# A change to a kernel

A Trainium2 kernel in raw Bass. Each change is traced through the code before it is run; then its result is given, and at the end why.

## The inputs

The reference program's inputs, by name, type and shape:

~~~text
x: float32 [6250, 64]
src: int32 [206250]
dst: int32 [206250]
edge_attr_16: float32 [206250, 16]
edge_attr_32: float32 [206250, 32]
L0_gnn_W1: float32 [80, 64]
L0_gnn_b1: float32 [64]
L0_gnn_Wres: float32 [64, 64]
L0_gnn_bres: float32 [64]
L1_gnn_Wq0: float32 [64, 64]
L1_gnn_bq0: float32 [64]
L1_gnn_Wk0: float32 [64, 64]
L1_gnn_bk0: float32 [64]
L1_gnn_Wv0: float32 [64, 64]
L1_gnn_bv0: float32 [64]
L1_gnn_We0: float32 [32, 64]
L1_gnn_Ws0: float32 [64, 64]
L1_gnn_bs0: float32 [64]
L1_gnn_Wq1: float32 [64, 64]
L1_gnn_bq1: float32 [64]
L1_gnn_Wk1: float32 [64, 64]
L1_gnn_bk1: float32 [64]
L1_gnn_Wv1: float32 [64, 64]
L1_gnn_bv1: float32 [64]
L1_gnn_We1: float32 [32, 64]
L1_gnn_Ws1: float32 [64, 64]
L1_gnn_bs1: float32 [64]
L1_gnn_Wq2: float32 [64, 64]
L1_gnn_bq2: float32 [64]
L1_gnn_Wk2: float32 [64, 64]
L1_gnn_bk2: float32 [64]
L1_gnn_Wv2: float32 [64, 64]
L1_gnn_bv2: float32 [64]
L1_gnn_We2: float32 [32, 64]
L1_gnn_Ws2: float32 [64, 64]
L1_gnn_bs2: float32 [64]
L1_gnn_prelu_a: float32 []
~~~

## The kernel

This version passes the check below. Parts that the changes do not touch are left out, as marked.

~~~python
import numpy as np
from contextlib import ExitStack
import concourse.bass as bass
from concourse import mybir
F32 = mybir.dt.float32
I32 = mybir.dt.int32
BF16 = mybir.dt.bfloat16
ALU = mybir.AluOpType
ACT = mybir.ActivationFunctionType
AX = mybir.AxisListType
BIG = 2.0 ** 99
EPS = 1e-5
T = 8
BE = 128 * T
BIAS = 6
W = 64
SL = 4
class Sizes:
    def __init__(self, n, e):
        self.n = n
        self.e = e
        self.blocks = -(-e // BE)
        self.blocks += self.blocks % 2
        self.tiles = -(-(n + 1 + W) // 128)
        self.nc = self.tiles * 128
        self.idle = n + 1
        self.peel = (self.blocks - 3) % 3
        self.smax = W + self.blocks + -(-(n + 1) // W) + 3 + 3
        assert self.idle + W <= self.nc and self.smax <= 512
class At:
    def __init__(self, i, c):
        self.i, self.c = i, c
    def __add__(self, d):
        return At(self.i, self.c + d)
    def __sub__(self, d):
        return At(self.i, self.c - d)
    @property
    def slot(self):
        return self.c % 3
    def times(self, k, add):
        return self.i * k + (self.c // 3 * k + add)
    def value(self):
        return self.i * 3 + self.c
def gnn_program(nc, z, a):
    ctx = ExitStack()
    with ctx:
        build(nc, z, a, ctx)
def build(nc, z, a, ctx):
    B, NCOL, NT, SM = z.blocks, z.nc, z.tiles, z.smax
    N = z.n
    def sb(name, shape, dt=F32):
        return ctx.enter_context(nc.sbuf_tensor(name, shape, dt))
    def pb(name, shape, dt=F32):
        return ctx.enter_context(nc.psum_tensor(name, shape, dt))
    def sem(name):
        return ctx.enter_context(nc.semaphore(name))
    XR = sb("XR", [128, NT, 64])
    WK = sb("WK", [128, NT, 64])
    hT = sb("hT", [65, NCOL])
    acc = sb("acc", [66, NCOL])
    SQ = sb("SQ", [128, NT, 64])
# ... lines 62 to 93 left out
    G = [sb(f"G{u}", [128, T, 128]) for u in range(3)]
# ... lines 95 to 98 left out
    O = [sb(f"O{u}", [128, T, W]) for u in range(3)]
    Ob = [sb(f"Ob{u}", [128, T, 2, W], BF16) for u in range(3)]
    OTs = [sb(f"OTs{u}", [128, T, 128], BF16) for u in range(3)]
    kj = sb("kj", [128, T, 64])
    vj = [sb(f"vj{u}", [128, T, 64]) for u in range(3)]
    vals = [sb(f"vals{u}", [128, T, 66]) for u in range(3)]
    al = [sb(f"al{u}", [128, 2 * T]) for u in range(3)]
    tb = [sb(f"tb{u}", [16, 128]) for u in range(3)]
    flg = [sb(f"flg{u}", [16, 128]) for u in range(3)]
    Fs = sb("Fs", [16, 128])
    fw = [sb(f"fw{u}", [128, T, 8], BF16) for u in range(3)]
    cont = [sb(f"cont{u}", [128, 1]) for u in range(3)]
    cr = sb("cr", [128, 8], BF16)
    fm = sb("fm", [128, T, 2])
    onb = sb("onb", [1, W], BF16)
    cb = sb("cb", [1, 2, 4 * (T + 1)], BF16)
    lm = [sb(f"lm{u}", [128, T]) for u in range(3)]
    X = sb("X", [W, 2, T + 1])
    Mm = sb("Mm", [W, 2])
    Mb = sb("Mb", [W, 8], BF16)
    d1 = sb("d1", [128, T, 2])
    df = sb("df", [W, 2])
    fb = sb("fb", [W, 66])
    dd = sb("dd", [128, T, 2])
# ... lines 123 to 133 left out
    def dram(name, shape, dt=F32):
        return nc.dram_tensor(name, shape, dt, kind="Internal").ap()
    PT = dram("PT", [NCOL, 192], BF16)
    KV = [dram(f"KV{l}", [NCOL, 128]) for l in range(3)]
    QT = [dram(f"QT{l}", [NCOL, 192], BF16) for l in range(3)]
    def place(names):
        return {n: k + 1 for k, n in enumerate(names)}
    def row(v, m):
        return v.rearrange("(a m) -> a m", a=1) if m else v
# ... lines 143 to 147 left out
    NWL = 4 + T + 3 * (6 + 4 + 2) + 1
    W_ALL = 16 * NWL
    HB = B // 2
    pSV = place(["bd16", "bd32", "cmb", "idb", "iof", "flf", "span", "shift", "zero", "one", "windows",
                 "windows1", "scan", "delta", "step", "step0", "pcol", "f0", "cmp0", "dlh0", "cmp1", "dlh1",
                 "base", "base1", "over", "base2", "tbase", "tblock", "n0", "n1", "n2", "ntr", "me0", "onb",
                 "cb", "cbh0", "cbh1"] + [f"flg{u}" for u in range(3)] + [f"one{u}" for u in range(3)])
    pSP = place(["t0", "d0", "t1", "d1", "f0", "s0", "s1", "g0", "g1"])
    pSG = place(["ident0", "cmat0", "e00", "ones", "ident", "cmat", "e0", "iota", "hone", "acc"])
    idle = float(z.idle)
# ... lines 158 to 175 left out
    def scalar_setup(e):
        e.dma_start(fl[:, 0, :], a["dst_first"]).then_inc(s_fl, 16)
        e.dma_start(fl[:, 1, :], a["dst_last"]).then_inc(s_fl, 16)
# ... lines 179 to 195 left out
    def vector_setup(e):
# ... lines 197 to 259 left out
        for u in range(3):
            e.memset(flg[u][:, :], 0.0).then_inc(su_V, 1)
            e.memset(vals[u][:, :, 64:66], 1.0).then_inc(su_V, 1)
    def tensor_setup(e):
        e.wait_ge(su_V, pSV["step0"])
# ... lines 265 to 278 left out
    NG = -(-NT // 4)
    tiles_of = [min(4, NT - 4 * c) for c in range(NG)]
    PART = 4
# ... lines 282 to 284 left out
    def node_phase(name, kind, l, H, weights, lhs_n, kv, qt):
        own = {k: sem(f"{name}_{k}") for k in "VPAG"}
        norm = kind in ("first", "mean")
        folds = kind != "first"
        tables = kind != "last"
        rows = 64 + H
        func = ACT.Relu if norm else ACT.Copy
# ... lines 292 to 310 left out
        for n, (fo, co, ta) in enumerate(rounds):
# ... lines 312 to 323 left out
            for c in ta:
                oP += [("mm", c, j) for j in range(tiles_of[c])]
                oA += [("ev", c, h) for h in range(0, tiles_of[c], 2)] + [("hi", c)]
                oV += [(o, c) for o in ("rr", "mi", "lo")]
            if tables and not norm:
                for c in co:
                    oP += [("tr", c, j) for j in range(tiles_of[c])]
                    oA += [("col", c)]
        pV, pP, pA, pG_ = place(oV), place(oP), place(oA), place(oG)
        def end_P(what, c):
            return pP[what, c, tiles_of[c] - 1]
        def round_of(c):
            return next(n for n, r in enumerate(rounds) if c in r[0])
        def cells(c):
            return slice(4 * c, 4 * c + tiles_of[c])
        def tensor(e, ready):
            for s, v in ready:
                e.wait_ge(s, v)
            for n, (fo, co, ta) in enumerate(rounds):
# ... lines 343 to 348 left out
                for c in ta:
                    rows_P(e, c)
                if tables and not norm:
                    for c in co:
                        columns_P(e, c)
# ... lines 354 to 366 left out
        def columns_P(e, c):
            if norm:
                e.wait_ge(own["V"], pV["nrm", round_of(c)])
            else:
                e.wait_ge(own["V"], pV[end_V, c])
            if c:
                e.wait_ge(own["A"], pA["col", c - 1])
            for j in range(tiles_of[c]):
                e.transpose(pE[2][0:64, 128 * j:128 * j + 128], WK[:, 4 * c + j, :],
                            ident[:, :]).then_inc(own["P"], 1)
        def rows_P(e, c):
            e.wait_ge(own["A"], pA["col", c])
            for h in range(0, tiles_of[c], 2):
                if c:
                    e.wait_ge(own["A"], pA["ev", c - 1, h])
                for j in range(min(2, tiles_of[c] - h)):
                    e.matmul(pE[h // 2][:, lhs_n * j:lhs_n * j + lhs_n],
                             hT[:, 512 * c + 128 * (h + j):512 * c + 128 * (h + j) + 128],
                             weights, start=True, stop=True).then_inc(own["P"], 1)
        def scalar(e, ready):
            for s, v in ready:
                e.wait_ge(s, v)
            for n, (fo, co, ta) in enumerate(rounds):
# ... lines 390 to 396 left out
                for c in ta:
                    rows_A(e, c)
                if tables and not norm:
                    for c in co:
                        columns_A(e, c)
        def columns_A(e, c):
            e.wait_ge(own["P"], end_P("tr", c))
            e.activation(hT[0:64, 512 * c:512 * c + 128 * tiles_of[c]],
                         pE[2][0:64, 0:128 * tiles_of[c]], func).then_inc(own["A"], 1)
# ... lines 406 to 420 left out
        def sync(e):
            for c in range(NG):
                g = c % SL
                cover = slice(512 * c, 512 * c + 128 * tiles_of[c])
                if kv is not None:
                    e.wait_ge(own["A"], pA["hi", c] - 1)
                    e.dma_start(kv[cover, :].rearrange("(t p) c -> p t c", p=128),
                                stg[:, g, 0:tiles_of[c], 0:128]).then_inc(s_t[g], 16)
                e.wait_ge(own["V"], pV["lo", c])
                e.dma_start(qt[cover, :].rearrange("(t p) c -> p t c", p=128),
                            stq[:, g, 0:tiles_of[c], :]).then_inc(s_t[g], 16)
        def pool(e):
            for c in range(NG):
                e.wait_ge(own["P"], end_P("ftr", c))
                e.memset(acc[:, 512 * c:512 * c + 128 * tiles_of[c]], 0.0).then_inc(own["G"], 1)
        def vector(e, ready):
            for s, v in ready:
                e.wait_ge(s, v)
            for n, (fo, co, ta) in enumerate(rounds):
                if folds:
                    for c in fo:
                        fold_V_ops(e, c)
                if norm and fo:
                    norm_V_ops(e, n, fo)
                for c in ta:
                    rows_V(e, c)
        def fold_V_ops(e, c):
            m, u = tiles_of[c], c % 2
            ra, rb = (pS, pG)[u], (pQ, pY)[u]
            pr = ra[:, 0:rows * m].rearrange("p (t c) -> p t c", c=rows)
            den = dn[:, u, 0:m, 0:H]
            val, tmp, xr = WK[:, cells(c), :], SQ[:, cells(c), :], XR[:, cells(c), :]
            skip = rb[:, 0:64 * m].rearrange("p (t c) -> p t c", c=64)
            e.wait_ge(own["P"], end_P("fmm", c))
            e.tensor_scalar(den, pr[:, :, 64:64 + H], 1.0 if kind == "mean" else 1e-16, None,
                            ALU.max if kind == "mean" else ALU.add).then_inc(own["V"], 1)
            e.wait_ge(own["V"], pV["den", c])
            e.reciprocal(den, den).then_inc(own["V"], 1)
            e.wait_ge(own["V"], pV["rcp", c])
            e.tensor_tensor(
                tmp.rearrange("p t (h c) -> p t h c", h=H), pr[:, :, 0:64].rearrange("p t (h c) -> p t h c", h=H),
                den.unsqueeze(3).to_broadcast([128, m, H, 64 // H]), ALU.mult).then_inc(own["V"], 1)
            e.wait_ge(own["V"], pV["avg", c])
            e.tensor_tensor(val, tmp, skip, ALU.add).then_inc(own["V"], 1)
            e.wait_ge(own["V"], pV["val", c])
            if kind == "mean":
                e.scalar_tensor_tensor(xr, val, 0.0, xr, ALU.max, ALU.add).then_inc(own["V"], 1)
            elif kind == "last":
                e.tensor_tensor(xr, xr, val, ALU.add).then_inc(own["V"], 1)
            else:
                e.tensor_scalar(tmp, val, 0.0, pra[:, 0:1], ALU.min, ALU.mult).then_inc(own["V"], 1)
                e.wait_ge(own["V"], pV["neg", c])
                e.scalar_tensor_tensor(val, val, 0.0, tmp, ALU.max, ALU.add).then_inc(own["V"], 1)
        def norm_V_ops(e, n, fo):
            ts = slice(4 * fo[0], min(4 * fo[-1] + 4, NT))
            wide = [st[:, k, ts].unsqueeze(2).to_broadcast([128, ts.stop - ts.start, 64]) for k in range(4)]
            if folds:
                e.wait_ge(own["V"], pV[end_V, fo[-1]])
            e.tensor_reduce(st[:, 0, ts], XR[:, ts, :], AX.X, ALU.add).then_inc(own["V"], 1)
            e.wait_ge(own["V"], pV["sum", n])
            e.tensor_scalar(st[:, 0, ts], st[:, 0, ts], 1.0 / 64, None, ALU.mult).then_inc(own["V"], 1)
            e.wait_ge(own["V"], pV["mean", n])
            e.tensor_tensor(WK[:, ts, :], XR[:, ts, :], wide[0], ALU.subtract).then_inc(own["V"], 1)
            e.wait_ge(own["V"], pV["cen", n])
            e.tensor_tensor(SQ[:, ts, :], WK[:, ts, :], WK[:, ts, :], ALU.mult).then_inc(own["V"], 1)
            e.wait_ge(own["V"], pV["sq", n])
            e.tensor_reduce(st[:, 1, ts], SQ[:, ts, :], AX.X, ALU.add).then_inc(own["V"], 1)
            e.wait_ge(own["V"], pV["ssq", n])
            e.tensor_scalar(st[:, 1, ts], st[:, 1, ts], 1.0 / 64, EPS, ALU.mult, ALU.add).then_inc(own["V"], 1)
            e.wait_ge(own["A"], pA["std", n])
            e.reciprocal(st[:, 3, ts], st[:, 2, ts]).then_inc(own["V"], 1)
            e.wait_ge(own["V"], pV["rstd", n])
            e.tensor_tensor(WK[:, ts, :], WK[:, ts, :], wide[3], ALU.mult).then_inc(own["V"], 1)
        def rows_V(e, c):
            g, m4 = c % SL, tiles_of[c]
            src = stg[:, g, 0:m4, lhs_n - 64:lhs_n]
            hi, lo, mi = (stq[:, g, 0:m4, 64 * k:64 * k + 64] for k in range(3))
            rr = rq[:, g, 0:m4, :]
            e.wait_ge(own["A"], pA["hi", c])
            e.tensor_tensor(rr, src, hi, ALU.subtract).then_inc(own["V"], 1)
            e.wait_ge(own["V"], pV["rr", c])
            e.tensor_copy(mi, rr).then_inc(own["V"], 1)
            e.wait_ge(own["V"], pV["mi", c])
            e.tensor_tensor(lo, rr, mi, ALU.subtract).then_inc(own["V"], 1)
        done = {k: (own[k], len(o)) for k, o in zip("VPAG", (oV, oP, oA, oG))}
        part_end = [pV[end_V, c1 - 1] if folds else 0 for c0, c1 in parts]
        return dict(V=vector, P=tensor, A=scalar, G=pool, S=sync, done=done, tables=list(zip(s_t, stored)),
                    parts=[(own["V"], v) for v in part_end])
    spare = sem("spare")
    def edge_pass(name, kind, l, heads, qtab, kvtab, eat):
        H, C = heads, 64 // heads
        scale = 1.0 / float(np.sqrt(np.float32(C)))
        att = kind == "att"
        AR = 64 + H
        if att:
            order = {
                "V": ["B fhi", "B fm", "B flo", "B cr", "A kj", "B X", "B Mhi", "B Mm", "B Mlo",
                      "B df", "A vj", "B d1", "B d", "Z cont", "Z last", "B vals", "A prod", "A alpha",
                      "A flag", "C facc", "C acc", "A scan", "Z O"],
                "P": ["B Fb", "B Mc"] + [f"B Mf{j}" for j in range(T)] + [f"B Mn{j}" for j in range(T)]
                     + [f"B Mf{T}", f"B Mn{T}"] + [f"A OT{m}" for m in range(T)]
                     + [f"B Me{j}" for j in range(T)] + ["C fac"] + [f"C agg{j}" for j in range(4)]
                     + [f"A q{j}" for j in range(2 * T)] + [f"C agg{j}" for j in range(4, T)]
                     + ["Z e0", "A aT", "Z e1"],
                "A": ["A tb", "A OTs", "B w", "B fb", "B fbw", "Z lb", "Z Ob"],
            }
        else:
            order = {
                "V": ["Z O", "C acc"],
                "P": ["A e0"] + [f"B agg{j}" for j in range(T)] + [f"A q{j}" for j in range(2 * T)]
                     + [f"Z OT{m}" for m in range(T)],
                "A": ["Z Ob", "A relu", "Z OTs"],
            }
        lead = {"Z": 2, "A": 1, "B": 0, "C": -1}
        prog = {k: sem(f"{name}_{k}") for k in "VPA"}
        s_i = [sem(f"{name}_i{u}") for u in range(3)]
        s_e = [sem(f"{name}_e{u}") for u in range(3)]
        s_l = [sem(f"{name}_l{u}") for u in range(3)]
        s_g = [sem(f"{name}_g{u}") for u in range(3)]
        stage = {k: {o[2:]: o[0] for o in order[k]} for k in order}
        pos = {k: {o[2:]: n for n, o in enumerate(order[k])} for k in order}
        K = {k: len(order[k]) for k in order}
        NL = 4 if att else 2
        def val(k, o, s):
            t4 = s + (BIAS - lead[stage[k][o]])
            return t4.times(3 * K[k], 0) + (t4.c % 3) * K[k] + pos[k][o] + 1
        def after(e, k, o, s):
            e.wait_ge(prog[k], val(k, o, s))
        def hold(e):
            e.sem_inc(spare, 1)
        def ge16(e, sems, per, s):
            e.wait_ge(sems[s.slot], s.times(16 * per, 16 * per))
        def v_O(e, s):
            u = s.slot
            ge16(e, s_i, 1, s)
            after(e, "P", "agg7", s - 3)
            return e.scalar_tensor_tensor(
                O[u][:, :, :], sdn[u][:, T:2 * T].unsqueeze(2).to_broadcast([128, T, W]),
                bf[:, bass.ds(s.value(), 1)],
                iof[:, 0:W].unsqueeze(1).to_broadcast([128, T, W]), ALU.subtract, ALU.is_equal)
        def v_last(e, s):
            u = s.slot
            ge16(e, s_i, 1, s)
            return e.tensor_tensor(lm[u][:, :], sdn[u][:, T:2 * T], sdn[u][:, 2 * T:3 * T], ALU.not_equal)
        def v_cont(e, s):
            u, before = s.slot, (s - 1).slot
            if isinstance(s.i, int) and s.i == 0 and s.c == 0:
                return e.memset(cont[u][:, :], 0.0)
            ge16(e, s_i, 1, s - 1)
            return e.tensor_scalar(cont[u][:, :], sdn[before][:, 2 * T - 1:2 * T],
                                   bf[:, bass.ds(s.value(), 1)], None, ALU.is_equal)
        def v_kj(e, s):
            u = s.slot
            ge16(e, s_g, T, s)
            after(e, "P", "e1", s)
            after(e, "V", "alpha", s - 1)
            return e.tensor_tensor(kj[:, :, :], G[u][:, :, 0:64],
                                   pE[u][:, :].rearrange("p (j c) -> p j c", c=64), ALU.add)
        def v_vj(e, s):
            u = s.slot
            return e.tensor_tensor(vj[u][:, :, :], G[u][:, :, 64:128],
                                   pE[u][:, :].rearrange("p (j c) -> p j c", c=64), ALU.add)
        def v_prod(e, s):
            after(e, "V", "kj", s)
            after(e, "P", "q15", s)
            return e.tensor_tensor(kj[:, :, :], kj[:, :, :], pQ[:, :].rearrange("p (j c) -> p j c", c=64), ALU.mult)
        def v_alpha(e, s):
            u = s.slot
            after(e, "V", "prod", s)
            return e.tensor_reduce(al[u][:, 0:H * T].rearrange("p (h j) -> p j h", h=H),
                                   kj[:, :, :].rearrange("p j (h c) -> p j h c", h=H), AX.X, ALU.add)
        def v_flag(e, s):
            u = s.slot
            after(e, "A", "tb", s)
            return e.tensor_tensor(flg[u][0:H * T, 1:128], tb[u][0:H * T, 0:127], tb[u][0:H * T, 1:128],
                                   ALU.subtract)
        def v_scan(e, s):
            u = s.slot
            after(e, "V", "flag", s)
            after(e, "P", "aT", s)
            return e.tensor_tensor_scan(Fs[0:H * T, :], flg[u][0:H * T, :], pAT[0:H * T, :], -BIG, ALU.add, ALU.max)
        def masked(e, s, out):
            return e.tensor_tensor(out, pFb[:, 0:H * T].rearrange("p (h j) -> p j h", h=H),
                                   lm[s.slot][:, :].unsqueeze(2).to_broadcast([128, T, H]), ALU.mult)
        def v_fhi(e, s):
            after(e, "P", "Fb", s)
            after(e, "V", "last", s)
            after(e, "P", f"Mn{T}", s - 3)
            return masked(e, s, fw[s.slot][:, :, 0:H])
        def v_fm(e, s):
            return masked(e, s, fm[:, :, 0:H])
        def v_flo(e, s):
            u = s.slot
            after(e, "V", "fm", s)
            return e.tensor_tensor(fw[u][:, :, H:2 * H], fm[:, :, 0:H], fw[u][:, :, 0:H], ALU.subtract)
        pmn = pMn[:, 0:(T + 1) * 2 * H].rearrange("p (j h) -> p j h", h=2 * H)
        pme = pMe[:, 0:T * 3 * H].rearrange("p (j h) -> p j h", h=3 * H)
        def v_cr(e, s):
            u = s.slot
            after(e, "V", "cont", s)
            return e.tensor_scalar(cr[:, 0:3 * H], pme[:, T - 1, :], cont[u][:, 0:1], None, ALU.mult)
        def v_X(e, s):
            after(e, "P", f"Mn{T}", s)
            return e.tensor_reduce(X[:, 0:H, :], pmn.rearrange("p j (k h) -> p h j k", h=H), AX.X, ALU.add)
        def v_Mhi(e, s):
            after(e, "V", "X", s)
            return e.tensor_reduce(Mb[:, 0:H], X[:, 0:H, :], AX.X, ALU.max)
        def v_Mm(e, s):
            return e.tensor_reduce(Mm[:, 0:H], X[:, 0:H, :], AX.X, ALU.max)
        def v_Mlo(e, s):
            after(e, "V", "Mm", s)
            return e.tensor_tensor(Mb[:, H:2 * H], Mm[:, 0:H], Mb[:, 0:H], ALU.subtract)
        def v_df(e, s):
            after(e, "A", "fbw", s - 1)
            return e.tensor_tensor(df[:, 0:H], X[:, 0:H, T], Mm[:, 0:H], ALU.subtract)
        def v_d1(e, s):
            u = s.slot
            after(e, "P", f"Me{T - 1}", s)
            return e.tensor_tensor(d1[:, :, 0:H], al[u][:, 0:H * T].rearrange("p (h j) -> p j h", h=H),
                                   pme[:, :, 0:H], ALU.subtract)
        def v_d(e, s):
            after(e, "V", "d1", s)
            return e.tensor_tensor(dd[:, :, 0:H], d1[:, :, 0:H], pme[:, :, H:2 * H], ALU.subtract)
        def v_vals(e, s):
            u = s.slot
            after(e, "A", "w", s)
            after(e, "V", "vj", s)
            return e.tensor_tensor(
                vals[u][:, :, 0:64].rearrange("p j (h c) -> p j h c", h=H),
                vj[u][:, :, :].rearrange("p j (h c) -> p j h c", h=H),
                vals[u][:, :, 64:64 + H].unsqueeze(3).to_broadcast([128, T, H, C]), ALU.mult)
        base_of = {}
        def v_facc(e, s):
            base_of[s.c] = e.value_load(tbl[0:1, 1, bass.ds(s.value(), 1)], min_val=0, max_val=z.idle)
            after(e, "P", "agg7", s)
            after(e, "V", "acc", s - 1)
            c = acc[0:AR, bass.ds(base_of[s.c], 1)]
            return e.tensor_scalar(c, c, pFac[0:AR, :], None, ALU.mult)
        def v_acc(e, s):
            if att:
                after(e, "V", "facc", s)
            else:
                base_of[s.c] = e.value_load(tbl[0:1, 1, bass.ds(s.value(), 1)], min_val=0, max_val=z.idle)
                after(e, "V", "acc", s - 1)
            after(e, "P", "agg7", s)
            c = acc[0:AR, bass.ds(base_of[s.c], W)]
            return e.tensor_tensor(c, c, pG[0:AR, 0:64], ALU.add)
        def p_e0(e, s):
            u = s.slot
            ge16(e, s_e, 1, s)
            if att:
                after(e, "V", "vj", s - 3)
                return e.matmul(pE[u][:, 0:256], ea[u][:, 0:128], bd32[:, l, :], start=True, stop=True)
            after(e, "A", "relu", s - 3)
            return e.matmul(pE[u][:, :], ea[u][:, 0:128], bd16[:, :], start=True, stop=False)
        def p_e1(e, s):
            u = s.slot
            return e.matmul(pE[u][:, 256:512], ea[u][:, 128:256], bd32[:, l, :], start=True, stop=True)
        def p_OT(e, s, m):
            u = s.slot
            if m == 0:
                after(e, "A", "Ob", s)
                hold(e)
            return e.transpose(pOT[:, 128 * m:128 * m + 128], Ob[u][:, m, :, :].rearrange("p a b -> p (a b)"), idb[:, :])
        def p_q(e, s, n):
            u = s.slot
            j, k = n // 2, n % 2
            if n == 0:
                after(e, "A", "OTs", s)
                ge16(e, s_l, NL, s)
                hold(e)
            out = pQ if att else pE[u]
            rows = W if k else 128
            return e.matmul(out[:, 64 * j:64 * j + 64], OTs[u][0:rows, j, :], qw[u][0:rows, 64 * k:64 * k + 64],
                            start=att and k == 0, stop=k == 1 if att else n == 2 * T - 1)
        def p_aT(e, s):
            u = s.slot
            after(e, "V", "alpha", s)
            hold(e)
            return e.transpose(pAT[0:H * T, :], al[u][:, 0:H * T], ident[:, :])
        def p_Fb(e, s):
            after(e, "V", "scan", s)
            hold(e)
            return e.transpose(pFb[:, 0:H * T], Fs[0:H * T, :], ident[0:H * T, 0:H * T])
        def p_Mc(e, s):
            after(e, "V", "X", s - 1)
            return e.matmul(pMn[:, 0:(T + 1) * 2 * H], onb[0:1, :], cb[0:1, H - 1, 0:(T + 1) * 2 * H],
                            start=True, stop=False)
        def p_Mf(e, s, j):
            u = s.slot
            if j == 0:
                after(e, "A", "Ob", s)
                hold(e)
            lhs = cmb[:, :] if j == T else Ob[u][:, j, 0, :]
            rhs = cr[:, 2 * H:3 * H] if j == T else fw[u][:, j, 2 * H:3 * H]
            return e.matmul(pmn[:, j, 0:H], lhs, rhs, start=False, stop=False)
        def p_Mn(e, s, j):
            u = s.slot
            if j == 0:
                after(e, "V", "cr", s)
                hold(e)
            lhs = cmb[:, :] if j == T else Ob[u][:, j, 0, :]
            rhs = cr[:, 0:2 * H] if j == T else fw[u][:, j, 0:2 * H]
            return e.matmul(pmn[:, j, :], lhs, rhs, start=False, stop=j == T)
        def p_Me(e, s, j):
            u = s.slot
            if j == 0:
                after(e, "V", "Mlo", s)
                hold(e)
            return e.matmul(pme[:, j, :], OTs[u][0:W, j, :], Mb[:, 0:3 * H],
                            start=True, stop=True)
        def p_agg(e, s, j):
            u = s.slot
            if j == 0:
                if att:
                    after(e, "V", "vals", s)
                else:
                    after(e, "A", "relu", s)
                after(e, "V", "acc", s - 1)
            return e.matmul(pG[0:AR, 0:64], vals[u][:, j, 0:AR], O[u][:, j, :], start=j == 0, stop=j == T - 1)
        def p_fac(e, s):
            after(e, "A", "fbw", s)
            after(e, "V", "acc", s - 1)
            return e.matmul(pFac[0:AR, :], fb[:, 0:AR], e0[:, :], start=True, stop=True)
        def a_tb(e, s):
            u = s.slot
            ge16(e, s_l, NL, s)
            after(e, "V", "flag", s - 3)
            return e.activation(tb[u][0:H * T, :], dr[u][0:H * T, :], ACT.Identity, scale=BIG)
        def a_lb(e, s):
            u = s.slot
            after(e, "V", "last", s)
            after(e, "P", f"Mn{T}", s - 3)
            return e.activation(fw[u][:, :, 2 * H:3 * H], lm[u][:, :].unsqueeze(2).to_broadcast([128, T, H]),
                                ACT.Copy, scale=BIG)
        def a_Ob(e, s):
            u = s.slot
            after(e, "V", "O", s)
            after(e, "P", f"Mn{T}" if att else "OT7", s - 3)
            return e.activation(Ob[u][:, :, :, :], O[u][:, :, :].unsqueeze(2).to_broadcast([128, T, 2, W]), ACT.Copy)
        def a_OTs(e, s):
            u = s.slot
            after(e, "P", "OT7", s)
            after(e, "P", "Me7" if att else "q15", s - 3)
            return e.activation(OTs[u][:, :, :], pOT[:, :].rearrange("p (a b) -> p a b", a=T), ACT.Copy)
        def a_fb(e, s):
            after(e, "V", "df", s)
            after(e, "P", "fac", s - 1)
            return e.activation(
                fb[:, 0:64].rearrange("p (h c) -> p h c", h=H),
                df[:, 0:H].unsqueeze(2).to_broadcast([W, H, C]), ACT.Exp, scale=scale)
        def a_fbw(e, s):
            return e.activation(fb[:, 64:64 + H], df[:, 0:H], ACT.Exp, scale=scale)
        def a_w(e, s):
            u = s.slot
            after(e, "V", "d", s)
            after(e, "P", "agg7", s - 3)
            return e.activation(vals[u][:, :, 64:64 + H], dd[:, :, 0:H], ACT.Exp, scale=scale)
        def a_relu(e, s):
            u = s.slot
            after(e, "P", "q15", s)
            after(e, "P", "agg7", s - 3)
            return e.activation(vals[u][:, :, 0:64], pE[u][:, :].rearrange("p (j c) -> p j c", c=64), ACT.Relu)
        def missing(e, k, t, first, last):
            t4 = t + BIAS
            n, m = pos[k][first], pos[k][last] + 1
            e.wait_ge(prog[k], t4.times(3 * K[k], 0) + t4.c % 3 * K[k] + n)
            e.sem_inc(prog[k], m - n)
        def vector_step(e, t, on):
            pV = prog["V"]
            zt, at, bt, ct = t + 2, t + 1, t, t - 1
            if not att:
                if "Z" in on:
                    v_O(e, zt).then_inc(pV, 1)
                else:
                    missing(e, "V", t, "O", "O")
                if "C" in on:
                    v_acc(e, ct).then_inc(pV, 1)
                else:
                    missing(e, "V", t, "acc", "acc")
                return
            if "B" in on:
                v_fhi(e, bt).then_inc(pV, 1)
                v_fm(e, bt).then_inc(pV, 1)
                v_flo(e, bt).then_inc(pV, 1)
                v_cr(e, bt).then_inc(pV, 1)
            else:
                missing(e, "V", t, "fhi", "cr")
            if "A" in on:
                v_kj(e, at).then_inc(pV, 1)
            else:
                missing(e, "V", t, "kj", "kj")
            if "B" in on:
                v_X(e, bt).then_inc(pV, 1)
                v_Mhi(e, bt).then_inc(pV, 1)
                v_Mm(e, bt).then_inc(pV, 1)
                v_Mlo(e, bt).then_inc(pV, 1)
                v_df(e, bt).then_inc(pV, 1)
            else:
                missing(e, "V", t, "X", "df")
            if "A" in on:
                v_vj(e, at).then_inc(pV, 1)
            else:
                missing(e, "V", t, "vj", "vj")
            if "B" in on:
                v_d1(e, bt).then_inc(pV, 1)
                v_d(e, bt).then_inc(pV, 1)
            else:
                missing(e, "V", t, "d1", "d")
            if "Z" in on:
                v_cont(e, zt).then_inc(pV, 1)
                v_last(e, zt).then_inc(pV, 1)
            else:
                missing(e, "V", t, "cont", "last")
            if "B" in on:
                v_vals(e, bt).then_inc(pV, 1)
            else:
                missing(e, "V", t, "vals", "vals")
            if "A" in on:
                v_prod(e, at).then_inc(pV, 1)
                v_alpha(e, at).then_inc(pV, 1)
                v_flag(e, at).then_inc(pV, 1)
            else:
                missing(e, "V", t, "prod", "flag")
            if "C" in on:
                v_facc(e, ct).then_inc(pV, 1)
                v_acc(e, ct).then_inc(pV, 1)
            else:
                missing(e, "V", t, "facc", "acc")
            if "A" in on:
                v_scan(e, at).then_inc(pV, 1)
            else:
                missing(e, "V", t, "scan", "scan")
            if "Z" in on:
                v_O(e, zt).then_inc(pV, 1)
            else:
                missing(e, "V", t, "O", "O")
        def tensor_step(e, t, on):
            pP = prog["P"]
            zt, at, bt, ct = t + 2, t + 1, t, t - 1
            if not att:
                if "A" in on:
                    p_e0(e, at).then_inc(pP, 1)
                else:
                    missing(e, "P", t, "e0", "e0")
                if "B" in on:
                    for j in range(T):
                        p_agg(e, bt, j).then_inc(pP, 1)
                else:
                    missing(e, "P", t, "agg0", f"agg{T - 1}")
                if "A" in on:
                    for j in range(2 * T):
                        p_q(e, at, j).then_inc(pP, 1)
                else:
                    missing(e, "P", t, "q0", f"q{2 * T - 1}")
                if "Z" in on:
                    for j in range(T):
                        p_OT(e, zt, j).then_inc(pP, 1)
                else:
                    missing(e, "P", t, "OT0", f"OT{T - 1}")
                return
            if "B" in on:
                p_Fb(e, bt).then_inc(pP, 1)
                p_Mc(e, bt).then_inc(pP, 1)
                for j in range(T):
                    p_Mf(e, bt, j).then_inc(pP, 1)
                for j in range(T):
                    p_Mn(e, bt, j).then_inc(pP, 1)
                p_Mf(e, bt, T).then_inc(pP, 1)
                p_Mn(e, bt, T).then_inc(pP, 1)
            else:
                missing(e, "P", t, "Fb", f"Mn{T}")
            if "A" in on:
                for j in range(T):
                    p_OT(e, at, j).then_inc(pP, 1)
            else:
                missing(e, "P", t, "OT0", f"OT{T - 1}")
            if "B" in on:
                for j in range(T):
                    p_Me(e, bt, j).then_inc(pP, 1)
            else:
                missing(e, "P", t, "Me0", f"Me{T - 1}")
            if "C" in on:
                p_fac(e, ct).then_inc(pP, 1)
                for j in range(4):
                    p_agg(e, ct, j).then_inc(pP, 1)
            else:
                missing(e, "P", t, "fac", "agg3")
            if "A" in on:
                for j in range(2 * T):
                    p_q(e, at, j).then_inc(pP, 1)
            else:
                missing(e, "P", t, "q0", f"q{2 * T - 1}")
            if "C" in on:
                for j in range(4, T):
                    p_agg(e, ct, j).then_inc(pP, 1)
            else:
                missing(e, "P", t, "agg4", f"agg{T - 1}")
            if "Z" in on:
                p_e0(e, zt).then_inc(pP, 1)
            else:
                missing(e, "P", t, "e0", "e0")
            if "A" in on:
                p_aT(e, at).then_inc(pP, 1)
            else:
                missing(e, "P", t, "aT", "aT")
            if "Z" in on:
                p_e1(e, zt).then_inc(pP, 1)
            else:
                missing(e, "P", t, "e1", "e1")
        def scalar_step(e, t, on):
            pA = prog["A"]
            zt, at, bt = t + 2, t + 1, t
            if not att:
                if "Z" in on:
                    a_Ob(e, zt).then_inc(pA, 1)
                else:
                    missing(e, "A", t, "Ob", "Ob")
                if "A" in on:
                    a_relu(e, at).then_inc(pA, 1)
                else:
                    missing(e, "A", t, "relu", "relu")
                if "Z" in on:
                    a_OTs(e, zt).then_inc(pA, 1)
                else:
                    missing(e, "A", t, "OTs", "OTs")
                return
            if "A" in on:
                a_tb(e, at).then_inc(pA, 1)
                a_OTs(e, at).then_inc(pA, 1)
            else:
                missing(e, "A", t, "tb", "OTs")
            if "B" in on:
                a_w(e, bt).then_inc(pA, 1)
                a_fb(e, bt).then_inc(pA, 1)
                a_fbw(e, bt).then_inc(pA, 1)
            else:
                missing(e, "A", t, "w", "fbw")
            if "Z" in on:
                a_lb(e, zt).then_inc(pA, 1)
                a_Ob(e, zt).then_inc(pA, 1)
            else:
                missing(e, "A", t, "lb", "Ob")
        def count_of(e):
            return e.value_load(ntr[0:1, 0:1], min_val=1, max_val=(SM - 3 - z.peel) // 3)
        def val_end(k, n):
            return n * (3 * K[k]) + (BIAS + 4 + z.peel) * K[k]
        def vector(e, begin):
            for s, v in begin:
                e.wait_ge(s, v)
            e.sem_inc(prog["V"], (BIAS - 2) * K["V"])
            n = count_of(e)
            vector_step(e, At(0, -2), "Z")
            vector_step(e, At(0, -1), "ZA")
            vector_step(e, At(0, 0), "ZAB")
            for c in range(1, 1 + z.peel):
                vector_step(e, At(0, c), "ZABC")
            with e.Fori(0, n) as i:
                for c in range(1 + z.peel, 4 + z.peel):
                    vector_step(e, At(i, c), "ZABC")
            vector_step(e, At(n, 1 + z.peel), "ABC")
            vector_step(e, At(n, 2 + z.peel), "BC")
            vector_step(e, At(n, 3 + z.peel), "C")
            e.wait_ge(prog["V"], val_end("V", n))
            hold(e)
        def tensor(e, begin):
            for s, v in begin:
                e.wait_ge(s, v)
            e.sem_inc(prog["P"], (BIAS - 2) * K["P"])
            n = count_of(e)
            tensor_step(e, At(0, -2), "Z")
            tensor_step(e, At(0, -1), "ZA")
            tensor_step(e, At(0, 0), "ZAB")
            for c in range(1, 1 + z.peel):
                tensor_step(e, At(0, c), "ZABC")
            with e.Fori(0, n) as i:
                for c in range(1 + z.peel, 4 + z.peel):
                    tensor_step(e, At(i, c), "ZABC")
            tensor_step(e, At(n, 1 + z.peel), "ABC")
            tensor_step(e, At(n, 2 + z.peel), "BC")
            tensor_step(e, At(n, 3 + z.peel), "C")
            e.wait_ge(prog["P"], val_end("P", n))
            hold(e)
        def scalar(e, begin):
            for s, v in begin:
                e.wait_ge(s, v)
            e.sem_inc(prog["A"], (BIAS - 2) * K["A"])
            n = count_of(e)
            scalar_step(e, At(0, -2), "Z")
            scalar_step(e, At(0, -1), "ZA")
            scalar_step(e, At(0, 0), "ZAB")
            for c in range(1, 1 + z.peel):
                scalar_step(e, At(0, c), "ZABC")
            with e.Fori(0, n) as i:
                for c in range(1 + z.peel, 4 + z.peel):
                    scalar_step(e, At(i, c), "ZABC")
            scalar_step(e, At(n, 1 + z.peel), "ABC")
            scalar_step(e, At(n, 2 + z.peel), "BC")
            scalar_step(e, At(n, 3 + z.peel), "C")
            e.wait_ge(prog["A"], val_end("A", n))
            hold(e)
        def block_of(e, s):
            return e.value_load(tbl[0:1, 0, bass.ds(s.value(), 1)], min_val=0, max_val=B - 1)
        def load_ids(e, s, b=None):
            u = s.slot
            b = block_of(e, s) if b is None else b
            after(e, "V", "cont" if att else "O", s - 2 if att else s - 3)
            if not att:
                hold(e)
            e.dma_start(sdn[u][:, :], a["sdn"][bass.ds(b, 1)].rearrange("a p c -> (a p) c")).then_inc(s_i[u], 16)
        def load_ea(e, s, b):
            u = s.slot
            after(e, "P", "e1" if att else "e0", s - 3)
            if not att:
                hold(e)
            e.dma_start(ea[u][:, 0:eat.shape[2]], eat[bass.ds(b, 1)].rearrange("a p c -> (a p) c")).then_inc(s_e[u], 16)
        def load_rest(e, s, b):
            u = s.slot
            if att:
                load_ea(e, s, b)
            base = e.value_load(tbl[0:1, 1, bass.ds(s.value(), 1)], min_val=0, max_val=z.idle)
            after(e, "P", "q15", s - 3)
            e.dma_start(qw[u][0:W, :], qtab[bass.ds(base, W), 0:128]).then_inc(s_l[u], 16)
            e.dma_start(qw[u][W:128, 0:64], qtab[bass.ds(base, W), 128:192]).then_inc(s_l[u], 16)
            if att:
                after(e, "A", "tb", s - 3)
                for h in range(2):
                    e.dma_start(dr[u][T * h:T * h + T, :],
                                a["dr"][bass.ds(b, 1)].rearrange("a p c -> (a p) c")).then_inc(s_l[u], 16)
        def every(e, begin, ready, f, do):
            for s, v in begin:
                e.wait_ge(s, v)
            n = count_of(e)
            first = [block_of(e, At(0, c)) for c in range(3)]
            for c in range(3):
                f(e, At(0, c), first[c])
            for s, v in ready:
                e.wait_ge(s, v)
            for c in range(3):
                do(At(0, c), first[c], False)
            for c in range(3, 3 + z.peel):
                do(At(0, c), block_of(e, At(0, c)), True)
            with e.Fori(0, n) as i:
                for c in range(3 + z.peel, 6 + z.peel):
                    do(At(i, c), block_of(e, At(i, c)), True)
        def sync(e, begin, ready):
            def do(s, b, ids):
                if ids and att:
                    load_ids(e, s, b)
                load_rest(e, s, b)
            every(e, begin, ready, load_ids if att else lambda *x: None, do)
        def pool_ids(e, begin, ready):
            def do(s, b, ids):
                if ids:
                    load_ids(e, s, b)
                load_ea(e, s, b)
            every(e, begin, ready, load_ids, do)
        def gathers(e, s):
            u = s.slot
            ge16(e, s_i, 1, s)
            hold(e)
            after(e, "V", "vj", s - 3)
            hold(e)
            for j in range(T):
                e.indirect_dma_start(G[u][:, j, :], None, kvtab,
                                     bass.IndirectOffsetOnAxis(ap=sdn[u][:, j:j + 1], axis=0)).then_inc(s_g[u], 16)
        def pool(e, begin, ready):
            for s, v in ready:
                e.wait_ge(s, v)
            n = count_of(e)
            for c in range(3 + z.peel):
                gathers(e, At(0, c))
            with e.Fori(0, n) as i:
                for c in range(3 + z.peel, 6 + z.peel):
                    gathers(e, At(i, c))
        return dict(V=vector, P=tensor, A=scalar, S=sync, G=pool if att else pool_ids)
    first = node_phase("first", "first", 0, 1, w1[:, :], 64, None, PT)
    mean_pass = edge_pass("m", "mean", 0, 1, PT, None, a["ea16"])
    mean_end = node_phase("mean_end", "mean", 0, 1, wkvq[:, 0, :], 192, KV[0], QT[0])
    att_pass, att_end = [], []
    for l in range(3):
        H = 2 if l < 2 else 1
        att_pass.append(edge_pass(f"a{l}", "att", l, H, QT[l], KV[l], a["ea32"]))
        if l < 2:
            att_end.append(node_phase(f"end{l}", "mid", l, H, wkvq[:, l + 1, :], 192, KV[l + 1], QT[l + 1]))
        else:
            att_end.append(node_phase("end2", "last", 2, H, None, 0, None, None))
    before = [mean_end, att_end[0], att_end[1]]
    tables_in = (su_V, pSV["ntr"])
    fold_V = sem("fold_ready_V")
    Mb_V = sem("Mb_ready_V")
    full = N // 128
    stores = len([1 for c0, c1 in parts if min(4 * c1, full) > 4 * c0]) + (1 if N % 128 else 0)
    block = ctx.enter_context(nc.Block())
    @block.sync
    def _(e):
        sync_setup(e)
        first["S"](e)
        mean_pass["S"](e, [tables_in], first["tables"] + [tables_in])
        mean_end["S"](e)
        for l in range(3):
            att_pass[l]["S"](e, [(fold_V, l + 1)], before[l]["tables"] + [tables_in])
            if l < 2:
# ... lines 1124 to 1134 left out
    def _(e):
        pool_setup(e)
        mean_pass["G"](e, [tables_in], first["tables"] + [tables_in])
        mean_end["G"](e)
        for l in range(3):
            att_pass[l]["G"](e, [], before[l]["tables"] + [tables_in])
            att_end[l]["G"](e)
    @block.scalar
    def _(e):
        scalar_setup(e)
        first["A"](e, [])
        mean_pass["A"](e, [tables_in])
        mean_end["A"](e, [])
        for l in range(3):
            att_pass[l]["A"](e, [(Mb_V, l + 1)])
            att_end[l]["A"](e, [])
    @block.vector
    def _(e):
        vector_setup(e)
        e.wait_ge(su_V, len(pSV))
        first["V"](e, [(s_x, 16)])
        mean_pass["V"](e, [(su_G, pSG["acc"]), first["done"]["V"]])
        e.memset(df[:, :], 0.0).then_inc(fold_V, 1)
        mean_end["V"](e, [(fold_V, 1)])
        for l in range(3):
            e.memset(Mb[:, :], BIG).then_inc(Mb_V, 1)
            att_pass[l]["V"](e, [before[l]["done"]["G"], before[l]["done"]["V"], (Mb_V, l + 1)])
            e.memset(df[:, :], 0.0).then_inc(fold_V, 1)
            att_end[l]["V"](e, [(fold_V, l + 2)])
    @block.tensor
    def _(e):
        tensor_setup(e)
        first["P"](e, [(su_G, pSG["hone"]), (s_w, W_ALL)])
        mean_pass["P"](e, [(s_w, W_ALL), first["done"]["V"], first["done"]["A"], (su_V, len(pSV))])
        mean_end["P"](e, [(fold_V, 1)])
        for l in range(3):
            att_pass[l]["P"](e, [(Mb_V, l + 1), before[l]["done"]["A"], before[l]["done"]["V"]])
            att_end[l]["P"](e, [(fold_V, l + 2)])
# ... lines 1173 to 1200 left out
def arrays_of(inputs, z):
    out = layout(*(np.asarray(inputs[k]) for k in ("x", "src", "dst", "edge_attr_16", "edge_attr_32")), z)
    for k in ("W1", "b1", "Wres", "bres"):
        out[k] = np.asarray(inputs["L0_gnn_" + k])
    for l in range(3):
        for k in ("Wq", "bq", "Wk", "bk", "Wv", "bv", "We", "Ws", "bs"):
            out[f"{k}{l}"] = np.asarray(inputs[f"L1_gnn_{k}{l}"])
    out["prelu"] = np.asarray(inputs["L1_gnn_prelu_a"]).reshape(1)
    return out
def kernel(**inputs):
    import concourse.bacc as bacc
    from concourse.bass_utils import run_bass_kernel_spmd
    z = Sizes(inputs["x"].shape[0], inputs["src"].shape[0])
    arrays = arrays_of(inputs, z)
    nc = bacc.Bacc("TRN2", target_bir_lowering=False, num_devices=1)
    a = {k: nc.dram_tensor(f"in_{k}", v.shape, mybir.dt.from_np(v.dtype), kind="ExternalInput").ap()
         for k, v in arrays.items()}
    a["out"] = nc.dram_tensor("out_0", (z.n, 64), F32, kind="ExternalOutput").ap()
    gnn_program(nc, z, a)
    r = run_bass_kernel_spmd(nc, [{f"in_{k}": v for k, v in arrays.items()}], core_ids=[0])
    return r.results[0]["out_0"]
~~~

## The check

Each version is built for the chip and then run in the instruction-level simulator with its race detector on. The run must end, and the outputs must be finite and agree with the reference within bounds. A version can fail by a data race, a semaphore race, a deadlock, NaN or inf, wrong values, a read of memory that it has not written, or a refusal by the build. The simulator fills memory that was never written with NaN and refuses most reads of bytes that still belong to an earlier tile.

## Change 1, to the kernel above

~~~diff
--- before.py
+++ after.py
@@ -514,8 +514,8 @@
         AR = 64 + H
         if att:
             order = {
-                "V": ["B fhi", "B fm", "B flo", "B cr", "A kj", "B X", "B Mhi", "B Mm", "B Mlo",
-                      "B df", "A vj", "B d1", "B d", "Z cont", "Z last", "B vals", "A prod", "A alpha",
+                "V": ["Z cont", "Z last", "B fhi", "B fm", "B flo", "B cr", "A kj", "B X", "B Mhi", "B Mm",
+                      "B Mlo", "B df", "A vj", "B d1", "B d", "B vals", "A prod", "A alpha",
                       "A flag", "C facc", "C acc", "A scan", "Z O"],
                 "P": ["B Fb", "B Mc"] + [f"B Mf{j}" for j in range(T)] + [f"B Mn{j}" for j in range(T)]
                      + [f"B Mf{T}", f"B Mn{T}"] + [f"A OT{m}" for m in range(T)]
@@ -799,6 +799,11 @@
                 else:
                     missing(e, "V", t, "acc", "acc")
                 return
+            if "Z" in on:
+                v_cont(e, zt).then_inc(pV, 1)
+                v_last(e, zt).then_inc(pV, 1)
+            else:
+                missing(e, "V", t, "cont", "last")
             if "B" in on:
                 v_fhi(e, bt).then_inc(pV, 1)
                 v_fm(e, bt).then_inc(pV, 1)
@@ -827,11 +832,6 @@
                 v_d(e, bt).then_inc(pV, 1)
             else:
                 missing(e, "V", t, "d1", "d")
-            if "Z" in on:
-                v_cont(e, zt).then_inc(pV, 1)
-                v_last(e, zt).then_inc(pV, 1)
-            else:
-                missing(e, "V", t, "cont", "last")
             if "B" in on:
                 v_vals(e, bt).then_inc(pV, 1)
             else:
@@ -1024,8 +1024,13 @@
         def load_ids(e, s, b=None):
             u = s.slot
             b = block_of(e, s) if b is None else b
-            after(e, "V", "cont" if att else "O", s - 2 if att else s - 3)
-            if not att:
+            if att:
+                after(e, "V", "cont", s - 2)
+                if not (isinstance(s.i, int) and s.c < 3):
+                    hold(e)
+                    ge16(e, s_g, T, s - 3)
+            else:
+                after(e, "V", "O", s - 3)
                 hold(e)
             e.dma_start(sdn[u][:, :], a["sdn"][bass.ds(b, 1)].rearrange("a p c -> (a p) c")).then_inc(s_i[u], 16)
         def load_ea(e, s, b):
~~~

### Trace

1. Hunks.
- Hunk 1: in `order["V"]` (att), "Z cont" and "Z last" move to positions 0 and 1. This alters `pos["V"]` and the `prog["V"]` wait values. K stays 23.
- Hunks 2 and 3: `v_cont(zt)` and `v_last(zt)` are emitted at the head of `vector_step`, not after `v_d`. They touch `cont[u]`, `lm[u]`, `sdn`, `bf` and `s_i`.
- Hunk 4: in att, `load_ids` keeps its wait on "cont" at s-2 and gains `hold` plus `ge16(s_g, T, s-3)`, skipped for the first three blocks. It touches `sdn[u]`, `s_g` and `spare`. The mean branch is unchanged in effect.

2. List against emission. New emission: cont, last, fhi, fm, flo, cr, kj, X, Mhi, Mm, Mlo, df, vj, d1, d, vals, prod, alpha, flag, facc, acc, scan, O. That matches the list, 23 entries. `missing(e, "V", t, "cont", "last")` gives n=0, m=2: it waits for the step's base count and adds 2. `missing("fhi","cr")` gives n=2, m=6, contiguous. `val` for op o, block s is (s+6-lead)·23+pos+1. At step -2 the initial `sem_inc` is 4·23=92, cont(0) gives 93 = (0+6-2)·23+1, last(0) gives 94, and `missing` fhi waits 92+2=94. The counts agree.

3. Guard in `load_ids`. Prologue calls use At(0,0..2): i is an int and c<3, so the new wait is skipped. Peel calls have c≥3 and loop calls have a register i, so both wait. For s=3, s-3=At(0,0), slot 0, value 0·128+(0·128+128)=128, which is 8 gathers × 16. For c=6, s-3 has c=3 and the value is i·128+256, the second batch on slot 0. No negative c reaches the wait.

4. Can a later batch fill the `s_g[u]` count? `gathers(s)` starts with `ge16(e, s_i, 1, s)`, which follows the load that waits here. At the wait only batch s-3 is in flight on that slot, so the count is met only by that batch. `v_kj` already waits on the same value.

5. Deadlock from the new wait? `gathers(s-3)` needs `s_i` of s-3, issued earlier on sync, and vj(s-6), emitted at step s-7. The load of s is first needed by `v_last(s)` at the head of step s-2. It waits cont(s-2) at the head of step s-4. Ahead of it on sync, `load_rest(s-1)` waits e1(s-4) at PE step s-6, q15(s-4) at step s-5 and tb(s-4) at step s-5. All lie in steps before s-2, so no cycle forms. In the prologue, loads 0..2 wait values at or below 93: cont(-2) is 2·23+1=47, cont(-1) is 70, cont(0) belongs to load 2 and is 93, a memset with no wait. last(0) needs load 0 only. This closes.

6. Readers of `sdn[u]` holding block b, against the load of b+3 into the same slot. The load waits `after(e, "V", "cont", s - 2)`, that is cont(b+1), emitted at step b-1.
- `v_last(b)` is at step b-2, and `v_O(b)` is the last op of step b-2. Both come before the awaited count, so the cumulative count covers them.
- `v_cont(b+1)` reads `sdn[before]` and is the awaited op itself.
- The gathers' offsets `sdn[u][:, j:j + 1]` were formerly covered because kj(b), with `ge16(e, s_g, T, s)`, preceded cont(b+1) in step b-1. Cont now comes first, and the new `ge16(s_g, T, s-3)` restores that order directly.
Every reader is ordered before the DMA write.

7. `cont[u]` write-after-read. `v_cont(s)` writes at the head of step s-2. The earlier reader of that slot is `v_cr(s-3)`, at position 5 of step s-3, as pointer scalar `cont[u][:, 0:1]`. `v_cont` waits only on `s_i`. Does vector wait on a count covering cr(s-3) in between? In step s-3, `v_Mhi` waits `after(e, "V", "X", s)`, position 7, and the count includes cr at position 5. `v_scan` waits flag and `v_acc` waits facc as well. The read has completed before the new write issues.

8. `lm[u]` write-after-read. `v_last(s)` writes at step s-2. Earlier readers are `v_fhi(s-3)` and `v_fm(s-3)` at step s-3, covered by the same V waits as in step 7. `a_lb(s-3)` reads it on ScalarE at step s-5. The chain is: `p_Mf` j=0 of block s-3 waits `after(e, "A", "Ob", s)`, Ob follows lb in the same A step so the count covers lb, and `v_X(s-3)` waits `Mn{T}` at step s-3. That is before the head of step s-2, so the chain survives the move.

9. Read-after-write of the moved results. `v_cr(s)` waits "cont" s, `v_fhi(s)` waits "last" s, and `a_lb(s)` waits "last" s. All go by name, so the new values follow.

10. Waits that moved with the block. `ge16(s_i, s-1)` and `ge16(s_i, s)` now come earlier in the step, so every later op still inherits them. `v_O` carries its own. Did other waiters lean on the cumulative position of cont or last? Formerly "last" s implied fhi..d of block s-2 were done.
- `a_lb(s)` writes `fw[u][:, :, 2H:3H]`. Its PE readers are Mf(s-3), covered by `after(e, "P", f"Mn{T}", s - 3)`. V writes only columns 0:2H, and in step s-2 it writes slot (s-2)%3, a different tensor.
- `a_lb` sits behind `a_fb(s-2)`, which waits df(s-2), so it still runs after most of that step.
- `a_Ob(s)` waits O(s), which is unmoved.
- `v_fhi(s)` waits last(s) from two steps earlier, long met in both versions.
No dependence is lost.

11. New neighbours on vector. The step head follows `v_O` of the previous step, which writes `O[u]`, and cont and last read neither it nor anything else freshly written. `v_vals` now follows `v_d` directly. It waits `a_w`, which waits "d", and it waits vj. `v_last` has two SBUF inputs from one tensor starting at partition 0, so the quadrant hang does not apply. In the tail, step At(n,1+peel) "ABC" opens with `missing`, waiting for the base count that `v_O` of the previous step completes. The later tail steps do the same after the missing O increment.

12. First read of `bf` and `sdn` at step -2: the `begin` waits and `count_of` precede it as before, and cont(0) is the memset branch. The writers of `bf` lie in `vector_setup`, which is partly left out.

13. Sequencer resources. The sync loop gains one register-valued wait per load, preceded by `hold`, of the same form as the waits in `gathers`. The Trainium skill does not say how many registers such expressions take. The growth is one expression per load.

14. Weighing. Counts agree, no wait cycle appears, and the write-after-read cases on `cont` and `lm` stay covered by in-step waits. The riskiest new access is the DMA into `sdn[u]` against the gathers' offset reads of block s-3, closed by `ge16(e, s_g, T, s - 3)`. A residual risk is a build refusal over the added sync wait. The forecast is a pass.

Verdict before the run: it passes the check (chance of passing: 82 in 100).

### Result

The version passed the check. It also gave the right result on a Trainium2 chip.

## Why change 1 passed

A near version failed with a data race:

~~~text
RaceCondition: Single-core race (core 0)
WRITE(sdn0) without proper synchronization with prior op READ(sdn0) that updates a0_g0 to 16, but this WRITE only waited on a0_g0 >= 0. The current op is SDMA packets on HWDGE queue of SP (qSPDynamicHW) engines 0,1,2,3,4,5,6,7,8,9,10,11,12,13,14,15 (#511 on engine 0).
Prior Instruction I-2129 :  PL DMACopy out=[dt.float32@G0_set:[[1024, 128], [1, 128]]] in=[dt.float32@KV0_set:[[128, 6400], [1, 128]], dt.int32@sdn0_set:[[24, 128], [1, 1]], R[Pool_last_index_2127]] queue=qPoolDynamic mode=Copy oob_is_err=True cce_op=AluOpType.bypass single_packet=False ant_dge_precooked=False  update:S[a0_g0]+=16
[cut]
~~~

From that version to this one:

~~~diff
--- before.py
+++ after.py
@@ -1025,6 +1025,11 @@
             u = s.slot
             b = block_of(e, s) if b is None else b
-            after(e, "V", "cont" if att else "O", s - 2 if att else s - 3)
-            if not att:
+            if att:
+                after(e, "V", "cont", s - 2)
+                if not (isinstance(s.i, int) and s.c < 3):
+                    hold(e)
+                    ge16(e, s_g, T, s - 3)
+            else:
+                after(e, "V", "O", s - 3)
                 hold(e)
             e.dma_start(sdn[u][:, :], a["sdn"][bass.ds(b, 1)].rearrange("a p c -> (a p) c")).then_inc(s_i[u], 16)
~~~

The weak place is the index table `sdn[u]`, which the sync DMA of block s overwrites while the gathers of block s-3 read their offsets from `sdn[u][:, j:j + 1]`. In the kernel before the change, the load's wait on "cont" s-2 covered them indirectly: in step s-4, `v_kj` of block s-3 came first and carried `ge16(e, s_g, T, s)`. Moving cont to the head of the step removes that cover. The added `ge16(e, s_g, T, s - 3)` restores it: for s=3 it waits for 8 × 16 = 128 on slot 0.

The near version moved cont without this wait. Its message names WRITE(sdn0) on qSPDynamicHW against I-2129, the Pool gather into `G0_set` with `sdn0_set` as offsets, and says the write "only waited on a0_g0 >= 0".

The rule comes from the Trainium skill, DMA: Bandwidth & Descriptors: separate DMAs on different queues, as the sync load and the Pool gathers here, are ordered through the earlier one's full completion count, which must have arrived before the later one is issued. The count is unambiguous by the code, since `gathers(s)` waits `ge16(e, s_i, 1, s)` on this very load. A late gather would likely fetch rows for the wrong block on a chip (not run).

The trace in hindsight. The forecast was right. Step 6 decided it: it listed the readers of `sdn[u]`, saw that `v_kj` no longer precedes cont, and named `ge16(e, s_g, T, s - 3)` as the replacement, the pair that the near version's message reports. Steps 3 and 4 supported it with the value 128 and the single batch in flight. The build doubt of steps 13 and 14, registers for the added sync wait, is settled: the kernel built. Step 12 rested on left-out lines of `vector_setup` for the writers of `bf`, and said so.

To carry over. When an op moves earlier in an engine's step and a DMA issuer waits on that op's cumulative count, list the ops it has jumped over and the waits they carried. Each reader of the overwritten buffer on another engine or queue, offset reads of indirect DMAs included, must still be covered by a completion wait or an explicit drain.
